# A change to a kernel

A Trainium2 kernel in raw Bass. Each change is traced through the code before it is run; then its result is given, and at the end why.

## The inputs

From the reference program:

~~~python
kernel_name = 'mk_flamingo_gated_d2_seqx_r8_b98d10'
~~~

The reference program's inputs, by name, type and shape:

~~~text
x: float32 [32, 128, 128]
ctx_1024: float32 [32, 128, 128]
g_xattn: float32 [2]
g_ffn: float32 [2]
L0_xattn_Wq: float32 [128, 128]
L0_xattn_bq: float32 [128]
L0_xattn_Wk: float32 [128, 128]
L0_xattn_bk: float32 [128]
L0_xattn_Wv: float32 [128, 128]
L0_xattn_bv: float32 [128]
L0_xattn_Wo: float32 [128, 128]
L0_xattn_bo: float32 [128]
L0_ffn_ln_scale: float32 [128]
L0_ffn_ln_bias: float32 [128]
L0_ffn_attn_w: float32 [128, 128]
L0_ffn_attn_b: float32 [128]
L0_ffn_gate_w: float32 [8, 128]
L0_ffn_w1: float32 [8, 128, 512]
L0_ffn_b1: float32 [8, 512]
L0_ffn_w2: float32 [8, 512, 128]
L0_ffn_b2: float32 [8, 128]
L0_ffn_next_w: float32 [128, 128]
L0_ffn_next_b: float32 [128]
L1_xattn_Wq: float32 [128, 1024]
L1_xattn_Wk: float32 [128, 1024]
L1_xattn_Wv: float32 [128, 1024]
L1_xattn_Wo: float32 [1024, 128]
L1_xattn_bo: float32 [128]
L1_ffn_router_w: float32 [8, 128]
L1_ffn_gate_w: float32 [8, 352, 128]
L1_ffn_up_w: float32 [8, 352, 128]
L1_ffn_down_w: float32 [8, 128, 352]
~~~

## The kernel

This version passes the check below. Parts that the changes do not touch are left out, as marked.

~~~python
from contextlib import ExitStack
import numpy as np
import concourse.bass as bass
from concourse import mybir
ALU = mybir.AluOpType
ACT = mybir.ActivationFunctionType
# ... lines 7 to 12 stand in the diff
PAIRS = B // 2
H = 16
D0 = P // H
G = 32
HD1 = 64
E = 8
H0 = 4
I1 = 352
CHUNKS = ((0, 128), (128, 128), (256, 96))
EPS = 1e-5
# ... lines 23 to 28 stand in the diff
    for n, (lhsT, rhs) in enumerate(pairs):
        last = nc.tensor.matmul(out, lhsT, rhs, start=start and n == 0, stop=stop and n == len(pairs) - 1,
                                skip_group_check=True)
# ... lines 32 to 34 left out
def load_and_prepare(nc, ctx, A, k):
    def sb(name, shape, dt=F32):
        return ctx.enter_context(nc.sbuf_tensor(name, shape, dt))
    k.x_sb = sb("x_sb", [P, B + AHEAD, ROW])
# ... lines 39 to 41 left out
    k.ident = sb("ident", [P, P])
# ... lines 43 to 65 left out
    k.up_hi = sb("up_hi", [P, E, I1], F16)
# ... lines 67 to 74 stand in the diff
    with ExitStack() as tmp:
        def tb(name, shape, dt=F32):
            return tmp.enter_context(nc.sbuf_tensor(name, shape, dt))
        def sem(name):
            return tmp.enter_context(nc.semaphore(name))
        small = tb("small", [P, 6, P])
        big = tb("big", [P, 3, H * HD1])
# ... lines 82 to 88 stand in the diff
        gu = tb("gu", [P, 2, 3, E, P])
        down = k.cT[:, :, :, :].rearrange("p a b n -> p (a b n)").bitcast(F32)[:, 0:E * I1].rearrange("p (e i) -> p e i", e=E)
        banks = [tmp.enter_context(nc.psum_tensor(f"setup_bank{n}", [P, 512], F32)) for n in range(8)]
        small_landed, big_landed, gu_landed = sem("small_landed"), sem("big_landed"), sem("gu_landed")
        g_landed, tg_ready, zeroed, const_ready = sem("g_landed"), sem("tg_ready"), sem("zeroed"), sem("const_ready")
        moved_ready, evacuated = sem("moved_ready"), sem("evacuated")
        split_hi, numbered, centred = sem("split_hi"), sem("numbered"), sem("centred")
# ... lines 96 to 111 left out
        for c, (c0, rows) in enumerate(CHUNKS):
# ... lines 113 to 123 left out
        total = {}
        with nc.Block() as block:
            @block.sync
            def _(sp):
                def load(dst, src, landed):
                    sp.dma_start(dst, src).then_inc(landed, 16)
                    total[landed.name] = total.get(landed.name, 0) + 16
                def on_all(v):
                    return v.rearrange("(a n) -> a n", a=1).broadcast_to([P, v.shape[0]])
                load(k.gates[:, 0:2], on_all(A["g_xattn"]), g_landed)
                load(k.gates[:, 2:4], on_all(A["g_ffn"]), g_landed)
                for n, name in enumerate(("L0_xattn_Wq", "L0_xattn_Wk", "L0_xattn_Wv", "L0_xattn_Wo",
                                          "L0_ffn_attn_w", "L0_ffn_next_w")):
# ... lines 137 to 144 stand in the diff
                for n, name in enumerate(("L1_xattn_Wq", "L1_xattn_Wk", "L1_xattn_Wv")):
                    load(big[:, n, :], A[name], big_landed)
                load(wo1[:, :, :], A["L1_xattn_Wo"].rearrange("(j p) n -> p j n", p=P), big_landed)
                for w, name in enumerate(("L1_ffn_gate_w", "L1_ffn_up_w")):
                    for c, (c0, rows) in enumerate(CHUNKS):
                        load(gu[0:rows, w, c, :, :], A[name][:, c0:c0 + rows, :].rearrange("e i h -> i e h"), gu_landed)
                load(down, A["L1_ffn_down_w"].rearrange("e h i -> h e i"), gu_landed)
                def column(v):
# ... lines 153 to 168 left out
            @block.gpsimd
            def _(pool):
                nc.gpsimd.memset(k.ident[:, :], 0.0).then_inc(zeroed, 1)
                nc.gpsimd.memset(k.stack_sel[:, :, :, :, :], 0.0).then_inc(zeroed, 1)
# ... lines 173 to 180 stand in the diff
                nc.gpsimd.affine_select(out=k.ident[:, :], in_=k.ident[:, :], compare_op=ALU.not_equal, fill=1.0,
                                        base=0, pattern=[[-1, P]], channel_multiplier=1).then_inc(const_ready, 1)
                nc.gpsimd.affine_select(out=k.pick_head[:, :, :], in_=k.pick_head[:, :, :], compare_op=ALU.not_equal,
                                        fill=1.0, base=0, pattern=[[-1, H], [0, P]], channel_multiplier=1)\
                    .then_inc(const_ready, 1)
                for n, copies in enumerate((slice(0, 4, 2), slice(1, 4, 2), slice(0, 2), slice(2, 4))):
                    part = k.stack_sel[:, n, :, copies, :]
                    nc.gpsimd.affine_select(out=part, in_=part, compare_op=ALU.not_equal, fill=1.0, base=0,
                                            pattern=[[-D0, H], [0, 2], [-1, D0]], channel_multiplier=1)\
                        .then_inc(const_ready, 1)
            @block.scalar
            def _(act):
                act.wait_ge(g_landed, 32)
                nc.scalar.activation(k.tg[:, :], k.gates[:, :], ACT.Tanh).then_inc(tg_ready, 1)
# ... lines 195 to 258 left out
    R = 4
    with ExitStack() as ctx:
        def sb(name, shape, dt=F32):
            return ctx.enter_context(nc.sbuf_tensor("l0_" + name, shape, dt))
        def sem(name):
            return ctx.enter_context(nc.semaphore("l0_" + name))
        carrier = sb("carrier", [P, 3])
        taker = sb("taker", [P, 2])
# ... lines 267 to 270 left out
        bias_row = sb("bias_row", [P, P])
# ... lines 272 to 280 left out
        sums = sb("sums", [P, 4 * P])
# ... lines 282 to 293 left out
        def row(t, n):
            return t[:, bass.ds(n, 1), 0:P].rearrange("p a n -> p (a n)")
# ... lines 296 to 307 left out
                def statistics(n, w):
                    nc.vector.bn_stats(bn[:, w, :], row(k.x_sb, n)).then_inc(bn_done, 1)
                    alone(nc, dve, carrier, bn_done, n + 1)
                    nc.vector.bn_aggr(stats[:, w, :], bn[:, w, :]).then_inc(stats_ready, 1)
                def transposed_lo(n):
                    dve.wait_ge(T_hi_ready, 2 * n + 2)
                    nc.vector.tensor_tensor(T_lo[:, :], front_bank[:, 0:P], T_hi[:, :], ALU.subtract).then_inc(T_lo_ready, 1)
                    nc.vector.tensor_tensor(row(k.cT_lo, n), front_bank[:, P:2 * P], row(k.cT_hi, n), ALU.subtract).then_inc(T_lo_ready, 1)
# ... lines 316 to 328 left out
                def maxima(n, r):
                    dve.wait_ge(scored, R * n + r + 1)
                    nc.vector.tensor_reduce(neg_max[:, 4 * r:4 * r + 4], score_bank[r][:, :].rearrange("p (j n) -> p j n", j=4),
                                            AX.X, ALU.max, negate=True).then_inc(max_ready, 1)
                def maxima_out(n):
                    dve.wait_ge(maxT_moved, n + 1)
                    nc.vector.tensor_copy(neg_maxT[0:H, :], misc_bank[0:H, P:2 * P]).then_inc(maxT_ready, 1)
# ... lines 336 to 575 left out
        def sb(name, shape, dt=F32):
            return ctx.enter_context(nc.sbuf_tensor("f0_" + name, shape, dt))
        def sem(name):
            return ctx.enter_context(nc.semaphore("f0_" + name))
# ... lines 580 to 583 left out
        var = sb("var", [P, 2, 2])
# ... lines 585 to 597 left out
        def row(n):
            return k.x_sb[:, bass.ds(n, 1), 0:P].rearrange("p a n -> p (a n)")
# ... lines 600 to 733 left out
def second_attention(nc, k):
    Q = 4
    with ExitStack() as ctx:
        def sb(name, shape, dt=F32):
            return ctx.enter_context(nc.sbuf_tensor("l1_" + name, shape, dt))
# ... lines 739 to 745 stand in the diff
        xn = sb("xn", [P, 2, P])
        bias_row = sb("bias_row", [P, P])
# ... lines 748 to 752 left out
        neg_max = sb("neg_max", [P, H])
# ... lines 754 to 770 stand in the diff
            return t[:, bass.ds(n, 1), 0:P].rearrange("p a n -> p (a n)")
        with nc.Block() as block:
            @block.vector
            def _(dve):
# ... lines 775 to 779 left out
                nc.vector.tensor_scalar(bias_row[:, :], k.bo[:, 1, :], k.tg[:, 1:2], None, ALU.mult).then_inc(primed, 1)
                nc.vector.memset(taker[:, :], 0.0).then_inc(summed, 4)
                nc.vector.memset(acc[:, :, :], 0.0).then_inc(x_done, 2)
# ... lines 783 to 788 stand in the diff
                    nc.vector.bn_aggr(stats[:, w, :], bn[:, w, :]).then_inc(stats_ready, 1)
                def transposed_lo(n):
                    dve.wait_ge(T_hi_ready, n + 1)
                    nc.vector.tensor_tensor(T_lo[:, :], tz_bank[:, 0:P], T_hi[:, :], ALU.subtract).then_inc(T_lo_ready, 1)
                def y_lo(n, w, q):
# ... lines 794 to 797 left out
                def maxima(n, w, q):
                    dve.wait_ge(scored, Q * n + q + 1)
                    nc.vector.tensor_reduce(neg_max[:, Q * q:Q * q + Q], a_ring(w, q)[:, :].rearrange("p (h n) -> p h n", h=Q),
                                            AX.X, ALU.max, negate=True).then_inc(max_ready, 1)
                def maxima_out(n, w):
                    dve.wait_ge(maxT_moved, n + 1)
                    nc.vector.tensor_copy(neg_maxT[0:H, :], a_ring(w, Q)[0:H, 0:P]).then_inc(maxT_ready, 1)
                def sums(n, w, m):
                    O = pv_bank[m % 2][:, 0:2 * (P + 1)].rearrange("p (h n) -> p h n", h=2)
                    dve.wait_ge(pv_done, 8 * n + m + 1)
                    nc.vector.reciprocal(inv[:, 2 * m:2 * m + 2], O[:, :, P]).then_inc(inv_ready, 1)
# ... lines 809 to 815 stand in the diff
                            nc.vector.tensor_scalar(total, O[:, h, 0:P], inv[:, j:j + 1], None, ALU.mult).then_inc(summed, 1)
                            continue
                        if m:
# ... lines 819 to 824 stand in the diff
                for q in range(Q):
                    y_lo(0, 0, q)
# ... lines 827 to 848 stand in the diff
                pool.wait_ge(summed, 4)
# ... lines 850 to 867 stand in the diff
                nc.scalar.activation(carrier[:, 2:3], carrier[:, 0:1], ACT.Exp).then_inc(exp_done, 2)
                def transposed_hi(n):
                    act.wait_ge(T_moved, n + 1)
                    nc.scalar.activation(T_hi[:, :], tz_bank[:, 0:P], ACT.Copy).then_inc(T_hi_ready, 1)
# ... lines 872 to 895 left out
            def _(pe):
# ... lines 897 to 930 left out
                def transpose_maxima(n, w):
                    pe.wait_ge(max_ready, Q * n + Q)
                    nc.tensor.transpose(a_ring(w, Q)[0:H, 0:P], neg_max[:, :], k.ident[:, :]).then_inc(maxT_moved, 1)
                def score_by_key(n, w, q):
# ... lines 935 to 940 left out
                                         start=h == 0, stop=False, skip_group_check=True)
# ... lines 942 to 951 stand in the diff
                    last.then_inc(pv_done, 1)
                transpose(0, 0, wait=False)
                for q in range(Q):
                    project_x(0, 0, q, wait=False)
                    project_context(0, 0, q)
# ... lines 957 to 1121 stand in the diff
    with ExitStack() as ctx:
        def sb(name, shape, dt=F32):
            return ctx.enter_context(nc.sbuf_tensor("f1_" + name, shape, dt))
        def sem(name):
            return ctx.enter_context(nc.semaphore("f1_" + name))
        rows = sb("rows", [P, TILES + 2 * U, ROW])
# ... lines 1128 to 1130 left out
        var = sb("var", [P, U])
# ... lines 1132 to 1140 left out
        taker = sb("taker", [P, 2 + U])
        token = sb("token", [P, U], mybir.dt.uint32)
        t_bank, *bank = [ctx.enter_context(nc.psum_tensor(f"f1_bank{n}", [P, 512], F32)) for n in range(1 + 2 * U)]
# ... lines 1144 to 1146 left out
        (primed, landed, bn_done, stats_ready, var_ready, rstd_ready, hn_ready, T_moved, T_hi_ready, T_lo_ready, gate_done, up_done,
         silu_ready, hid_ready, hidT_moved, hidT_ready, down_done, token_ready, result_ready, result_free, stored) = map(sem, names)
        PIECES = ((P, slice(0, 2)), (CHUNKS[2][1], slice(2, 3)))
        def row(n):
            return rows[:, bass.ds(n, 1), 0:P].rearrange("p a n -> p (a n)")
        with nc.Block() as block:
# ... lines 1153 to 1170 stand in the diff
                    for v in range(U):
                        nc.vector.bn_aggr(stats[:, v, :], bn[:, v, :]).then_inc(stats_ready, 1)
                    dve.wait_ge(stats_ready, U * i + U)
                    nc.vector.tensor_scalar(var[:, :], stats[:, :, 1], EPS, None, ALU.add).then_inc(var_ready, 1)
                def normalised(i):
                    dve.wait_ge(rstd_ready, i + 1)
                    for v in range(U):
                        nc.vector.tensor_scalar(hn[:, v, :], row(U * i + v), stats[:, v, 0:1], rstd[:, v:v + 1],
                                                ALU.subtract, ALU.mult).then_inc(hn_ready, 1)
                def transposed_lo(i):
                    dve.wait_ge(T_hi_ready, i + 1)
                    nc.vector.tensor_tensor(T_lo[:, :], t_bank[:, 0:U * P], T_hi[:, :], ALU.subtract).then_inc(T_lo_ready, 1)
# ... lines 1183 to 1297 left out
def build(nc, A, out):
    with ExitStack() as ctx:
        k = Setup()
        load_and_prepare(nc, ctx, A, k)
# ... lines 1302 to 1308 stand in the diff
          'L0_ffn_w1', 'L0_ffn_b1', 'L0_ffn_w2', 'L0_ffn_b2', 'L0_ffn_next_w', 'L0_ffn_next_b', 'L1_xattn_Wq', 'L1_xattn_Wk',
# ... lines 1310 to 1323 left out
~~~

## The check

Each version is built for the chip and then run in the instruction-level simulator with its race detector on. The run must end, and the outputs must be finite and agree with the reference within bounds. A version can fail by a data race, a semaphore race, a deadlock, NaN or inf, wrong values, a read of memory that it has not written, or a refusal by the build. The simulator fills memory that was never written with NaN and refuses most reads of bytes that still belong to an earlier tile.

## Change 1, to the kernel above

~~~diff
--- before.py
+++ after.py
@@ -7,6 +7,7 @@
 F32 = mybir.dt.float32
 F16 = mybir.dt.float16
 BF16 = mybir.dt.bfloat16
+I32 = mybir.dt.int32
 AX = mybir.AxisListType
 P = 128
 B = 32
@@ -23,6 +24,9 @@
 TILES = B + E - 1
 AHEAD = 8
 TILES_STEP = 3
+LISTED = TILES + 2 * TILES_STEP
+REGION = B * P + P
+CONSTS = 3 + 3 * E + TILES_STEP
 ROW = P + 4
 def both_products(nc, out, pairs, start=True, stop=True):
     last = None
@@ -67,8 +71,10 @@
     k.up_lo = sb("up_lo", [P, E, I1], F16)
     k.downT = sb("downT", [P, 3, E, P])
     k.routerT = sb("routerT", [P, E])
-    k.tile_expert = sb("tile_expert", [1, TILES // TILES_STEP], mybir.dt.int32)
-    k.sorted_rows = nc.dram_tensor("sorted_rows", ((TILES + 6) * P, ROW), F32, kind="Internal").ap()
+    k.tile_expert = sb("tile_expert", [1, TILES // TILES_STEP], I32)
+    k.tile_row = sb("tile_row", [1, LISTED], I32)
+    k.empty_row = sb("empty_row", [P, ROW])
+    k.expert_rows = nc.dram_tensor("expert_rows", (E * REGION + (LISTED - B) * P, ROW), F32, kind="Internal").ap()
     k.rows_cleared = ctx.enter_context(nc.semaphore("rows_cleared"))
     k.x_landed = ctx.enter_context(nc.semaphore("x_landed"))
     k.ffn0_landed = ctx.enter_context(nc.semaphore("ffn0_landed"))
@@ -82,7 +88,6 @@
         bigT = tb("bigT", [P, 3, 8, P])
         wo1 = tb("wo1", [P, 8, P])
         numbers = tb("numbers", [P, B], mybir.dt.int32)
-        empty_row = tb("empty_row", [P, ROW])
         router = tb("router", [E, P])
         router_c = tb("router_c", [E, P])
         router_bn = tb("router_bn", [E, 8])
@@ -137,8 +142,8 @@
                     load(small[:, n, :], A[name], small_landed)
                 load(router[:, :], A["L1_ffn_router_w"], small_landed)
                 sp.wait_ge(zeroed, 9)
-                sp.dma_start(k.sorted_rows.rearrange("(j p) w -> p j w", p=P),
-                             empty_row[:, :].rearrange("p (a w) -> p a w", a=1).broadcast_to([P, TILES + 6, ROW])).then_inc(k.rows_cleared, 16)
+                sp.dma_start(k.expert_rows[E * REGION:, :].rearrange("(j p) w -> p j w", p=P),
+                             k.empty_row[:, :].rearrange("p (a w) -> p a w", a=1).broadcast_to([P, LISTED - B, ROW])).then_inc(k.rows_cleared, 16)
                 for b0 in range(0, B, 8):
                     load(k.x_sb[:, b0:b0 + 8, 0:P], A["x"][b0:b0 + 8].rearrange("b t d -> t b d"), k.x_landed)
                     load(k.ctx_sb[:, b0:b0 + 8, :], A["ctx_1024"][b0:b0 + 8].rearrange("b t d -> t b d"), k.x_landed)
@@ -173,8 +178,8 @@
                 nc.gpsimd.memset(k.pick_head[:, :, :], 0.0).then_inc(zeroed, 1)
                 nc.gpsimd.memset(k.x_sb[:, B:B + AHEAD, :], 0.0).then_inc(zeroed, 1)
                 nc.gpsimd.memset(k.x_sb[:, 0:B, P:ROW], 0.0).then_inc(zeroed, 1)
-                nc.gpsimd.memset(empty_row[:, 0:P], 0.0).then_inc(zeroed, 1)
-                nc.gpsimd.memset(empty_row[:, P:ROW], float(B * P)).then_inc(zeroed, 1)
+                nc.gpsimd.memset(k.empty_row[:, 0:P], 0.0).then_inc(zeroed, 1)
+                nc.gpsimd.memset(k.empty_row[:, P:ROW], float(B * P)).then_inc(zeroed, 1)
                 nc.gpsimd.iota(numbers[:, :], pattern=[[P, B]], base=0, channel_multiplier=1).then_inc(zeroed, 1)
                 nc.gpsimd.memset(k.ctx_sb[:, B:B + 3, :], 0.0).then_inc(zeroed, 1)
                 pool.wait_ge(zeroed, 9)
@@ -739,7 +744,7 @@
         def sem(name):
             return ctx.enter_context(nc.semaphore("l1_" + name))
         carrier = sb("carrier", [P, 3])
-        taker = sb("taker", [P, 2])
+        taker = sb("taker", [P, 8])
         bn = sb("bn", [P, 2, 6])
         stats = sb("stats", [P, 2, 2])
         work = sb("work", [P, 2, 4])
@@ -754,17 +759,50 @@
         neg_maxT = sb("neg_maxT", [P, P], BF16)
         probs = sb("probs", [P, H, P])
         inv = sb("inv", [P, H])
-        acc = sb("acc", [P, 2, P])
+        acc = sb("acc", [P, 2, ROW])
+        rows = sb("rows", [P, 2, ROW])
+        rowsT = sb("rowsT", [P, 2, P])
+        logits = sb("logits", [P, 2, E])
+        best = sb("best", [P, 2])
+        equal = sb("equal", [P, 2, E])
+        less8 = sb("less8", [P, E])
+        first = sb("first", [P, 2])
+        onehot = sb("onehot", [P, 2, E], BF16)
+        before = sb("before", [P, P], BF16)
+        ones = sb("ones", [P, P], BF16)
+        ranks = sb("ranks", [P, 3, E])
+        place = sb("place", [P, 2, E])
+        slot = sb("slot", [P, 2])
+        slot_i = sb("slot_i", [P, 2], mybir.dt.uint32)
+        region = sb("region", [P, E])
+        ends = sb("ends", [P, E])
+        tiles_i = sb("tiles_i", [1, E], I32)
+        tiles = sb("tiles", [1, E])
+        upto = sb("upto", [1, 2, 4 + E])
+        skip = sb("skip", [1, E])
+        tile_no_i = sb("tile_no_i", [1, LISTED, E], I32)
+        tile_no = sb("tile_no", [1, LISTED, E])
+        passed = sb("passed", [1, LISTED, E])
+        skipped = sb("skipped", [1, LISTED, E])
+        owner = sb("owner", [1, LISTED])
+        offset = sb("offset", [1, LISTED])
+        digit = sb("digit", [1, TILES_STEP])
+        digits = sb("digits", [1, LISTED // TILES_STEP, TILES_STEP])
+        code = sb("code", [1, LISTED // TILES_STEP])
+        ends_i = sb("ends_i", [1, E], I32)
         tz_bank, y_bank = (ctx.enter_context(nc.psum_tensor(f"l1_{name}", [P, 512], F32)) for name in ("tz", "y"))
         a_bank, b_bank, pv_bank = (
             [ctx.enter_context(nc.psum_tensor(f"l1_{name}{n}", [P, 512], F32)) for n in range(2)]
             for name in ("a", "b", "pv"))
         names = ("primed bn_done stats_ready norm_step xn_ready bias_added T_moved T_hi_ready T_lo_ready y_done Y_hi_ready "
                  "Y_lo_ready z_done Z_ready scored max_ready maxT_moved maxT_ready shifted exp_done pv_done inv_ready "
-                 "summed x_done").split()
+                 "summed x_done consts ones_ready rowsT_moved rowsT_ready routed chosen chose ranked placing slots_ready scattered "
+                 "tiling ends_ready filled").split()
         (primed, bn_done, stats_ready, norm_step, xn_ready, bias_added, T_moved, T_hi_ready, T_lo_ready, y_done, Y_hi_ready,
          Y_lo_ready, z_done, Z_ready, scored, max_ready, maxT_moved, maxT_ready, shifted, exp_done, pv_done, inv_ready,
-         summed, x_done) = map(sem, names)
+         summed, x_done, consts, ones_ready, rowsT_moved, rowsT_ready, routed, chosen, chose, ranked, placing, slots_ready, scattered,
+         tiling, ends_ready, filled) = map(sem, names)
+        SIDE = 2 * (P + 1)
         def a_ring(w, unit):
             return a_bank[(w * (Q + 1) + unit) % 2]
         def row(t, n):
@@ -783,6 +821,15 @@
                 dve.wait_ge(primed, 6)
                 dve.wait_ge(summed, 4)
                 dve.wait_ge(x_done, 2)
+                nc.vector.memset(ones[:, :], 1.0).then_inc(consts, 1)
+                nc.vector.memset(upto[:, :, 0:4], 0.0).then_inc(consts, 1)
+                for e in range(E):
+                    nc.vector.memset(less8[:, e:e + 1], float(e - E)).then_inc(consts, 1)
+                    nc.vector.memset(region[:, e:e + 1], float(e * REGION)).then_inc(consts, 1)
+                    nc.vector.memset(ends[:, e:e + 1], float(e * REGION)).then_inc(consts, 1)
+                for n in range(TILES_STEP):
+                    nc.vector.memset(digit[:, n:n + 1], float(E ** n)).then_inc(consts, 1)
+                dve.wait_ge(consts, CONSTS)
                 def statistics(n, w):
                     nc.vector.bn_stats(bn[:, w, :], row(k.x_sb, n)).then_inc(bn_done, 1)
                     alone(nc, dve, carrier, bn_done, n + 1)
@@ -809,7 +856,7 @@
                     if m == 0:
                         dve.wait_ge(bias_added, n + 1)
                     dve.wait_ge(inv_ready, 8 * n + m + 1)
-                    for h, total in enumerate((row(k.x_sb, n), acc[:, w, :])):
+                    for h, total in enumerate((row(k.x_sb, n), acc[:, w, 0:P])):
                         j = 2 * m + h
                         if m == 0 and h == 1:
                             dve.wait_ge(x_done, n + 1)
@@ -819,6 +866,51 @@
                             dve.wait_ge(summed, 16 * n + j + 3)
                         nc.vector.scalar_tensor_tensor(out=total, in0=O[:, h, 0:P], scalar=inv[:, j:j + 1], in1=total,
                                                        op0=ALU.mult, op1=ALU.add).then_inc(summed, 1)
+                def rows_transposed(j, v, sums=None):
+                    dve.wait_ge(rowsT_moved, 2 * j + v + 1)
+                    if sums is not None:
+                        dve.wait_ge(pv_done, sums)
+                    nc.vector.tensor_copy(rowsT[:, v, :], pv_bank[v][:, SIDE:SIDE + P]).then_inc(rowsT_ready, 1)
+                def logits_out(j, sums=None):
+                    dve.wait_ge(routed, j + 1)
+                    if sums is not None:
+                        dve.wait_ge(pv_done, sums)
+                    nc.vector.tensor_copy(logits[:, :, :].rearrange("p v e -> p (v e)"), pv_bank[0][:, SIDE:SIDE + 2 * E]).then_inc(chosen, 1)
+                def each(t):
+                    return t.rearrange("p (v a) -> p v a", a=1).broadcast_to([P, 2, E])
+                def both(t):
+                    return t.rearrange("p (a e) -> p a e", a=1).broadcast_to([P, 2, E])
+                def choose(j, part):
+                    dve.wait_ge(chosen, 4 * j + part + 1)
+                    if part == 0:
+                        nc.vector.tensor_reduce(best[:, :], logits[:, :, :], AX.X, ALU.max).then_inc(chosen, 1)
+                    elif part == 1:
+                        nc.vector.tensor_tensor(equal[:, :, :], logits[:, :, :], each(best[:, :]), ALU.is_equal).then_inc(chosen, 1)
+                    elif part == 2:
+                        nc.vector.tensor_tensor(equal[:, :, :], equal[:, :, :], both(less8[:, :]), ALU.mult).then_inc(chosen, 1)
+                def chosen_out(j, part):
+                    if part == 0:
+                        dve.wait_ge(chosen, 4 * j + 4)
+                        nc.vector.tensor_reduce(first[:, :], equal[:, :, :], AX.X, ALU.min).then_inc(chose, 1)
+                    else:
+                        dve.wait_ge(chose, 2 * j + 1)
+                        nc.vector.tensor_tensor(onehot[:, :, :], both(less8[:, :]), each(first[:, :]), ALU.is_equal).then_inc(chose, 1)
+                def ranks_out(j, sums=None):
+                    dve.wait_ge(ranked, j + 1)
+                    if sums is not None:
+                        dve.wait_ge(pv_done, sums)
+                    nc.vector.tensor_copy(ranks[:, :, :].rearrange("p v e -> p (v e)"), pv_bank[0][:, SIDE:SIDE + 3 * E]).then_inc(placing, 1)
+                def put(j, part):
+                    dve.wait_ge(placing, 5 * j + part + 1)
+                    if part == 0:
+                        nc.vector.tensor_tensor(place[:, :, :], ranks[:, 0:2, :], both(ends[:, :]), ALU.add).then_inc(placing, 1)
+                    elif part == 1:
+                        nc.vector.tensor_tensor(place[:, :, :], place[:, :, :], onehot[:, :, :], ALU.mult).then_inc(placing, 1)
+                    elif part == 2:
+                        nc.vector.tensor_reduce(slot[:, :], place[:, :, :], AX.X, ALU.add).then_inc(placing, 1)
+                    elif part == 3:
+                        nc.vector.tensor_copy(slot_i[:, :], slot[:, :]).then_inc(slots_ready, 1)
+                        nc.vector.tensor_tensor(ends[:, :], ends[:, :], ranks[:, 2, :], ALU.add).then_inc(placing, 1)
                 statistics(0, 0)
                 statistics(1, 1)
                 transposed_lo(0)
@@ -827,22 +919,101 @@
                     maxima(0, 0, q)
                 maxima_out(0, 0)
                 transposed_lo(1)
-                with dve.Fori(0, PAIRS) as i:
+                def step(n, u, route=None):
+                    f, w, j = n + 1, 1 - u, route
+                    for q in range(Q):
+                        y_lo(f, w, q)
+                        if q:
+                            for h in range(2):
+                                if j is not None and u == 0:
+                                    if q == 1:
+                                        rows_transposed(j, h, 8 * n + h + 1)
+                                    elif (q, h) == (2, 0):
+                                        logits_out(j, 8 * n + 3)
+                                    elif q == 2:
+                                        choose(j, 0)
+                                    else:
+                                        choose(j, 1 + h)
+                                elif j is not None:
+                                    if (q, h) == (1, 0):
+                                        ranks_out(j, 8 * n + 1)
+                                    elif q == 1:
+                                        put(j, 0)
+                                    elif q == 2:
+                                        put(j, 1 + h)
+                                    elif h == 0:
+                                        put(j, 3)
+                                sums(n, u, 2 * q - 2 + h)
+                        else:
+                            dve.wait_ge(xn_ready, n + 1)
+                            statistics(n + 2, u)
+                        maxima(f, w, q)
+                    transposed_lo(f + 1)
+                    maxima_out(f, w)
+                    if j is not None and u == 0:
+                        chosen_out(j, 0)
+                    sums(n, u, 2 * Q - 2)
+                    if j is not None and u == 0:
+                        chosen_out(j, 1)
+                    sums(n, u, 2 * Q - 1)
+                step(0, 0)
+                step(1, 1)
+                with dve.Fori(1, PAIRS) as i:
                     for u in range(2):
-                        n, f, w = 2 * i + u, 2 * i + u + 1, 1 - u
-                        for q in range(Q):
-                            y_lo(f, w, q)
-                            if q:
-                                sums(n, u, 2 * q - 2)
-                                sums(n, u, 2 * q - 1)
-                            else:
-                                dve.wait_ge(xn_ready, n + 1)
-                                statistics(n + 2, u)
-                            maxima(f, w, q)
-                        transposed_lo(f + 1)
-                        maxima_out(f, w)
-                        sums(n, u, 2 * Q - 2)
-                        sums(n, u, 2 * Q - 1)
+                        step(2 * i + u, u, i - 1)
+                j = PAIRS - 1
+                for v in range(2):
+                    rows_transposed(j, v)
+                logits_out(j)
+                for part in range(3):
+                    choose(j, part)
+                for part in range(2):
+                    chosen_out(j, part)
+                ranks_out(j)
+                for part in range(4):
+                    put(j, part)
+                done = [0]
+                def then(ins):
+                    done[0] += 1
+                    ins.then_inc(tiling, 1)
+                    dve.wait_ge(tiling, done[0])
+                dve.wait_ge(placing, 5 * PAIRS)
+                nc.vector.tensor_copy(ends_i[:, :], ends[0:1, :]).then_inc(ends_ready, 1)
+                then(nc.vector.scalar_tensor_tensor(out=tiles_i[:, :], in0=ends[0:1, :], scalar=float(P - 1), in1=region[0:1, :],
+                                                    op0=ALU.add, op1=ALU.subtract))
+                then(nc.vector.tensor_scalar(tiles_i[:, :], tiles_i[:, :], 7, None, ALU.arith_shift_right))
+                then(nc.vector.tensor_copy(tiles[:, :], tiles_i[:, :]))
+                nc.vector.tensor_copy(tile_no[:, :, :], tile_no_i[:, :, :]).then_inc(ends_ready, 1)
+                nc.vector.tensor_scalar(skip[:, :], tiles[:, :], float(-P), float(REGION), ALU.mult, ALU.add).then_inc(ends_ready, 1)
+                then(nc.vector.tensor_copy(upto[:, 0, 4:4 + E], tiles[:, :]))
+                for n in range(3):
+                    old, new, d = upto[:, n % 2], upto[:, 1 - n % 2], 2 ** n
+                    then(nc.vector.tensor_tensor(new[:, 4:4 + E], old[:, 4:4 + E], old[:, 4 - d:4 - d + E], ALU.add))
+                over_tiles = lambda t: t.rearrange("p (a e) -> p a e", a=1).broadcast_to([1, LISTED, E])
+                dve.wait_ge(ends_ready, 3)
+                then(nc.vector.tensor_tensor(passed[:, :, :], over_tiles(upto[:, 1, 4:4 + E]), tile_no[:, :, :], ALU.is_le))
+                nc.vector.tensor_tensor(skipped[:, :, :], passed[:, :, :], over_tiles(skip[:, :]), ALU.mult).then_inc(ends_ready, 1)
+                then(nc.vector.tensor_reduce(owner[:, :], passed[:, :, :], AX.X, ALU.add))
+                dve.wait_ge(ends_ready, 4)
+                nc.vector.tensor_reduce(offset[:, :], skipped[:, :, :], AX.X, ALU.add).then_inc(ends_ready, 1)
+                then(nc.vector.scalar_tensor_tensor(out=digits[:, :, :], in0=owner[:, :].rearrange("p (s n) -> p s n", n=TILES_STEP), scalar=float(E - 1),
+                                                    in1=digit[:, :].rearrange("p (a n) -> p a n", a=1).broadcast_to([1, LISTED // TILES_STEP, TILES_STEP]),
+                                                    op0=ALU.min, op1=ALU.mult))
+                dve.wait_ge(ends_ready, 5)
+                nc.vector.scalar_tensor_tensor(out=k.tile_row[:, :], in0=tile_no[:, :, 0], scalar=float(P), in1=offset[:, :],
+                                               op0=ALU.mult, op1=ALU.add).then_inc(ends_ready, 1)
+                then(nc.vector.tensor_reduce(code[:, :], digits[:, :, :], AX.X, ALU.add))
+                then(nc.vector.scalar_tensor_tensor(out=k.tile_expert[:, :], in0=code[:, 1:TILES // TILES_STEP + 1], scalar=float(E ** TILES_STEP),
+                                                    in1=code[:, 0:TILES // TILES_STEP], op0=ALU.mult, op1=ALU.add))
+                dve.wait_ge(ends_ready, 6)
+            @block.sync
+            def _(sp):
+                sp.wait_ge(ends_ready, 1)
+                _, rows_from = nc.values_load_multi_w_load_instructions(ends_i[:, :], [mybir.EngineType.SP], min_val=0,
+                                                                        max_val=(E - 1) * REGION + B * P)
+                for start in rows_from:
+                    sp.dma_start(k.expert_rows[bass.ds(start, P), :], k.empty_row[:, :]).then_inc(filled, 16)
+                sp.wait_ge(filled, 16 * E)
             @block.gpsimd
             def _(pool):
                 pool.wait_ge(primed, 6)
@@ -850,18 +1021,47 @@
                 def normal(n, w):
                     pool.wait_ge(stats_ready, n + 1)
                     normalise(nc, pool, stats[:, w, :], row(k.x_sb, n), xn[:, w, :], work[:, w, :], norm_step, 3 * n).then_inc(xn_ready, 1)
+                nc.gpsimd.memset(before[:, :], 1.0).then_inc(ones_ready, 1)
+                nc.gpsimd.iota(tile_no_i[:, :, :], pattern=[[1, LISTED], [0, E]], base=0, channel_multiplier=0).then_inc(consts, 1)
+                pool.wait_ge(ones_ready, 1)
+                nc.gpsimd.affine_select(out=before[:, :], in_=before[:, :], compare_op=ALU.is_gt, fill=0.0, base=0,
+                                        pattern=[[1, P]], channel_multiplier=-1).then_inc(ones_ready, 1)
+                def take(column, semaphore, value):
+                    pool.wait_ge(semaphore, value)
+                    nc.gpsimd.tensor_tensor(taker[:, column:column + 1], taker[:, 0:1], taker[:, 0:1], ALU.add)
+                def bias(n, column):
+                    take(column, xn_ready, n + 1)
+                    nc.gpsimd.tensor_tensor(row(k.x_sb, n), row(k.x_sb, n), bias_row[:, :], ALU.add).then_inc(bias_added, 1)
+                def scatter(j):
+                    take(1, slots_ready, j + 1)
+                    for v in range(2):
+                        nc.gpsimd.indirect_dma_start(k.expert_rows[:, :], bass.IndirectOffsetOnAxis(slot_i[:, v:v + 1], 0),
+                                                     rows[:, v, :], None).then_inc(scattered, 16)
+                def rows_out(n, u, j=None):
+                    if j is not None:
+                        take(2, scattered, 32 * j + 32)
+                    take(6 + u, summed, 16 * n + 20)
+                    nc.gpsimd.tensor_tensor(rows[:, u, :].rearrange("p (a n) -> p a n", a=1), k.x_sb[:, bass.ds(n, 1), :],
+                                            acc[:, u, :].rearrange("p (a n) -> p a n", a=1), ALU.add).then_inc(x_done, 1)
+                def pair(i, j=None):
+                    bias(2 * i, 4)
+                    pool.wait_ge(T_moved, 2 * i + 1)
+                    normal(2 * i + 2, 0)
+                    bias(2 * i + 1, 5)
+                    pool.wait_ge(T_moved, 2 * i + 2)
+                    normal(2 * i + 3, 1)
+                    if j is not None:
+                        scatter(j)
+                    rows_out(2 * i, 0, j)
+                    rows_out(2 * i + 1, 1)
                 normal(0, 0)
                 normal(1, 1)
-                with pool.Fori(0, PAIRS) as i:
-                    for u in range(2):
-                        n = 2 * i + u
-                        pool.wait_ge(xn_ready, n + 1)
-                        nc.gpsimd.tensor_tensor(row(k.x_sb, n), row(k.x_sb, n), bias_row[:, :], ALU.add).then_inc(bias_added, 1)
-                        pool.wait_ge(T_moved, n + 1)
-                        normal(n + 2, u)
-                        pool.wait_ge(summed, 16 * n + 20)
-                        nc.gpsimd.tensor_tensor(taker[:, 1:2], taker[:, 0:1], taker[:, 0:1], ALU.add)
-                        nc.gpsimd.tensor_tensor(row(k.x_sb, n), row(k.x_sb, n), acc[:, u, :], ALU.add).then_inc(x_done, 1)
+                pair(0)
+                pool.wait_ge(k.rows_cleared, 16)
+                with pool.Fori(1, PAIRS) as i:
+                    pair(i, i - 1)
+                scatter(PAIRS - 1)
+                pool.wait_ge(scattered, 16 * B)
             @block.scalar
             def _(act):
                 act.wait_ge(primed, 6)
@@ -942,10 +1142,30 @@
                     last = both_products(nc, out[:, :], [(row(c, n), y[:, w, Q * q:Q * q + Q, :].rearrange("p h n -> p (h n)"))
                                                          for c, y in ((k.cT_hi, Y_hi), (k.cT_hi, Y_lo), (k.cT_lo, Y_hi))], start=False)
                     last.then_inc(shifted, 1)
-                def weigh(n, w, m):
+                def route_transpose(j, v):
+                    pe.wait_ge(x_done, 2 * j + v + 3)
+                    nc.tensor.transpose(pv_bank[v][:, SIDE:SIDE + P], rows[:, v, 0:P], k.ident[:, :]).then_inc(rowsT_moved, 1)
+                def route_logits(j):
+                    pe.wait_ge(rowsT_ready, 2 * j + 2)
+                    for v in range(2):
+                        last = nc.tensor.matmul(pv_bank[0][:, SIDE + v * E:SIDE + v * E + E], rowsT[:, v, :], k.routerT[:, :], start=True, stop=True)
+                    last.then_inc(routed, 1)
+                def route_ranks(j):
+                    pe.wait_ge(chose, 2 * j + 2)
+                    for v, parts in enumerate(([(before, 0)], [(before, 1), (ones, 0)], [(ones, 0), (ones, 1)])):
+                        last = both_products(nc, pv_bank[0][:, SIDE + v * E:SIDE + v * E + E], [(t[:, :], onehot[:, u, :]) for t, u in parts])
+                    last.then_inc(ranked, 1)
+                def weigh(n, w, m, route=None):
                     if m % 2 == 0:
                         pe.wait_ge(exp_done, Q * n + m // 2 + 3)
                     pe.wait_ge(summed, 16 * n + 2 * m + 2)
+                    if route is not None:
+                        if w == 0 and m < 2:
+                            route_transpose(route, m)
+                        elif w == 0 and m == 2:
+                            route_logits(route)
+                        elif w == 1 and m == 0:
+                            route_ranks(route)
                     for h in range(2):
                         last = nc.tensor.matmul(pv_bank[m % 2][:, h * (P + 1):(h + 1) * (P + 1)], probs[:, 2 * m + h, :],
                                                 Z[:, w, 2 * m + h, :], start=True, stop=True)
@@ -957,165 +1177,34 @@
                     score_by_query(0, 0, q, wait=False)
                 transpose_maxima(0, 0)
                 transpose(1, 1)
-                with pe.Fori(0, PAIRS) as i:
+                def step(n, u, route=None):
+                    f, w = n + 1, 1 - u
+                    for q in range(Q):
+                        project_x(f, w, q)
+                        score_by_key(n, u, q)
+                        if q == 1:
+                            pe.wait_ge(Z_ready, Q * n + Q)
+                        if q:
+                            weigh(n, u, 2 * q - 2, route)
+                        project_context(f, w, q)
+                        if q:
+                            weigh(n, u, 2 * q - 1, route)
+                        score_by_query(f, w, q)
+                    transpose(f + 1, u)
+                    weigh(n, u, 2 * Q - 2)
+                    weigh(n, u, 2 * Q - 1)
+                    transpose_maxima(f, w)
+                step(0, 0)
+                step(1, 1)
+                pe.wait_ge(consts, CONSTS)
+                pe.wait_ge(ones_ready, 2)
+                with pe.Fori(1, PAIRS) as i:
                     for u in range(2):
-                        n, f, w = 2 * i + u, 2 * i + u + 1, 1 - u
-                        for q in range(Q):
-                            project_x(f, w, q)
-                            score_by_key(n, u, q)
-                            if q == 1:
-                                pe.wait_ge(Z_ready, Q * n + Q)
-                            if q:
-                                weigh(n, u, 2 * q - 2)
-                            project_context(f, w, q)
-                            if q:
-                                weigh(n, u, 2 * q - 1)
-                            score_by_query(f, w, q)
-                        transpose(f + 1, u)
-                        weigh(n, u, 2 * Q - 2)
-                        weigh(n, u, 2 * Q - 1)
-                        transpose_maxima(f, w)
-def route(nc, k):
-    N = 4
-    STEPS = B // N
-    BE = B * E
-    LISTED = TILES // TILES_STEP * 8
-    with ExitStack() as ctx:
-        def sb(name, shape, dt=F32):
-            return ctx.enter_context(nc.sbuf_tensor("r_" + name, shape, dt))
-        def sem(name):
-            return ctx.enter_context(nc.semaphore("r_" + name))
-        xs = sb("xs", [P, 2, N, P])
-        xT = sb("xT", [P, 2, N * P])
-        best = sb("best", [P, B])
-        equal = sb("equal", [P, B, E])
-        less8 = sb("less8", [P, E])
-        first = sb("first", [P, B])
-        onehot = sb("onehot", [P, B, E], BF16)
-        before = sb("before", [P, P], BF16)
-        ones = sb("ones", [P, P], BF16)
-        totals = sb("totals", [P, B, E])
-        runs = sb("runs", [P, 2, 16 + B, E])
-        tiles_i = sb("tiles_i", [P, E], mybir.dt.int32)
-        tiles = sb("tiles", [P, E])
-        ends = sb("ends", [P, 2, 4 + E])
-        place = sb("place", [P, B, E])
-        slot = sb("slot", [P, B])
-        slot_i = sb("slot_i", [P, B], mybir.dt.uint32)
-        tile_no = sb("tile_no", [1, LISTED, E])
-        tile_no_i = sb("tile_no_i", [1, LISTED, E], mybir.dt.int32)
-        passed = sb("passed", [1, LISTED, E])
-        digit = sb("digit", [1, 8])
-        packed = sb("packed", [1, LISTED // 8])
-        owner = sb("owner", [1, LISTED])
-        bank = [ctx.enter_context(nc.psum_tensor(f"r_bank{n}", [P, 512], F32)) for n in range(5)]
-        names = "primed ones_ready copied T_moved xT_ready routed chose ranked step slots_ready scattered".split()
-        primed, ones_ready, copied, T_moved, xT_ready, routed, chose, ranked, step, slots_ready, scattered = map(sem, names)
-        with nc.Block() as block:
-            @block.scalar
-            def _(act):
-                with act.Fori(0, STEPS // 2) as i:
-                    for w in range(2):
-                        act.wait_ge(T_moved, 2 * i + w + 1)
-                        nc.scalar.activation(xs[:, w, :, :], k.x_sb[:, bass.ds(2 * N * i + N * w, N), 0:P], ACT.Copy).then_inc(copied, 1)
-            @block.tensor
-            def _(pe):
-                pe.wait_ge(primed, 18)
-                logits = bank[4][:, 0:BE]
-                with pe.Fori(0, STEPS // 2) as i:
-                    for w in range(2):
-                        pe.wait_ge(copied, 2 * i + w + 1)
-                        pe.wait_ge(xT_ready, 2 * i + w + 1)
-                        for u in range(N):
-                            last = nc.tensor.transpose(bank[w][:, u * P:u * P + P], xs[:, w, u, :], k.ident[:, :])
-                        last.then_inc(T_moved, 1)
-                    for w in range(2):
-                        pe.wait_ge(xT_ready, 2 * i + w + 3)
-                        for u in range(N):
-                            last = nc.tensor.matmul(bank[4][:, bass.ds((2 * N * i + N * w + u) * E, E)], xT[:, w, u * P:u * P + P],
-                                                    k.routerT[:, :], start=True, stop=True)
-                        last.then_inc(routed, 1)
-                pe.wait_ge(chose, 1)
-                pe.wait_ge(ones_ready, 2)
-                oh = onehot[:, :, :].rearrange("p b e -> p (b e)")
-                nc.tensor.matmul(bank[2][:, 0:BE], before[:, :], oh, start=True, stop=True).then_inc(ranked, 1)
-                nc.tensor.matmul(bank[3][:, 0:BE], ones[:, :], oh, start=True, stop=True).then_inc(ranked, 1)
-            @block.gpsimd
-            def _(pool):
-                nc.gpsimd.memset(before[:, :], 1.0).then_inc(ones_ready, 1)
-                nc.gpsimd.iota(tile_no_i[:, :, :].rearrange("p (s n) e -> p s n e", n=8), pattern=[[TILES_STEP, TILES // TILES_STEP], [1, 8], [0, E]], base=0, channel_multiplier=0).then_inc(primed, 1)
-                pool.wait_ge(ones_ready, 1)
-                nc.gpsimd.affine_select(out=before[:, :], in_=before[:, :], compare_op=ALU.is_gt, fill=0.0, base=0,
-                                        pattern=[[1, P]], channel_multiplier=-1).then_inc(ones_ready, 1)
-                pool.wait_ge(slots_ready, 1)
-                pool.wait_ge(k.rows_cleared, 16)
-                for b in range(B):
-                    nc.gpsimd.indirect_dma_start(k.sorted_rows[:, :], bass.IndirectOffsetOnAxis(slot_i[:, b:b + 1], 0),
-                                                 k.x_sb[:, b, :], None).then_inc(scattered, 16)
-                pool.wait_ge(scattered, 16 * B)
-            @block.vector
-            def _(dve):
-                nc.vector.memset(ones[:, :], 1.0).then_inc(primed, 1)
-                for n in range(8):
-                    nc.vector.memset(digit[:, n:n + 1], float(E ** n) if n < 2 * TILES_STEP else 0.0).then_inc(primed, 1)
-                for e in range(E):
-                    nc.vector.memset(less8[:, e:e + 1], float(e - E)).then_inc(primed, 1)
-                nc.vector.memset(runs[:, :, 0:16, :], 0.0).then_inc(T_moved, 1)
-                nc.vector.memset(ends[:, :, 0:4], 0.0).then_inc(T_moved, 1)
-                nc.vector.memset(first[:, 0:1], 0.0).then_inc(xT_ready, 2)
-                with dve.Fori(0, STEPS // 2) as i:
-                    for w in range(2):
-                        dve.wait_ge(T_moved, 2 * i + w + 3)
-                        nc.vector.tensor_copy(xT[:, w, :], bank[w][:, :]).then_inc(xT_ready, 1)
-                steps = [0]
-                def then(ins):
-                    steps[0] += 1
-                    ins.then_inc(step, 1)
-                    dve.wait_ge(step, steps[0])
-                def over(t, axis):
-                    return t.rearrange("p (a e) -> p a e", a=1).broadcast_to([P, B, E]) if axis == 1 else \
-                        t.rearrange("p (b a) -> p b a", a=1).broadcast_to([P, B, E])
-                dve.wait_ge(routed, STEPS)
-                dve.wait_ge(primed, 18)
-                logits = bank[4][:, 0:BE].rearrange("p (b e) -> p b e", b=B)
-                then(nc.vector.tensor_reduce(best[:, :], logits, AX.X, ALU.max))
-                then(nc.vector.tensor_tensor(equal[:, :, :], logits, over(best[:, :], 2), ALU.is_equal))
-                then(nc.vector.tensor_tensor(place[:, :, :], equal[:, :, :], over(less8[:, :], 1), ALU.mult))
-                then(nc.vector.tensor_reduce(first[:, :], place[:, :, :], AX.X, ALU.min))
-                nc.vector.tensor_tensor(onehot[:, :, :], over(less8[:, :], 1), over(first[:, :], 2), ALU.is_equal).then_inc(chose, 1)
-                dve.wait_ge(ranked, 2)
-                dve.wait_ge(chose, 1)
-                nc.vector.tensor_copy(totals[:, :, :], bank[3][:, 0:BE].rearrange("p (b e) -> p b e", b=B)).then_inc(chose, 1)
-                then(nc.vector.tensor_copy(runs[:, 0, 16:16 + B, :], bank[3][:, 0:BE].rearrange("p (b e) -> p b e", b=B)))
-                for n in range(5):
-                    old, new, d = runs[:, n % 2], runs[:, 1 - n % 2], 2 ** n
-                    then(nc.vector.tensor_tensor(new[:, 16:16 + B, :], old[:, 16:16 + B, :], old[:, 16 - d:16 - d + B, :], ALU.add))
-                run = runs[:, 1]
-                then(nc.vector.tensor_scalar(tiles_i[:, :], run[:, 16 + B - 1, :], float(P - 1), None, ALU.add))
-                then(nc.vector.tensor_scalar(tiles_i[:, :], tiles_i[:, :], 7, None, ALU.arith_shift_right))
-                then(nc.vector.tensor_copy(tiles[:, :], tiles_i[:, :]))
-                then(nc.vector.tensor_copy(ends[:, 0, 4:4 + E], tiles[:, :]))
-                for n in range(3):
-                    old, new, d = ends[:, n % 2], ends[:, 1 - n % 2], 2 ** n
-                    then(nc.vector.tensor_tensor(new[:, 4:4 + E], old[:, 4:4 + E], old[:, 4 - d:4 - d + E], ALU.add))
-                end = ends[:, 1, 4:4 + E]
-                then(nc.vector.tensor_tensor(tiles[:, :], end, tiles[:, :], ALU.subtract))
-                then(nc.vector.tensor_scalar(tiles[:, :], tiles[:, :], float(P), None, ALU.mult))
-                then(nc.vector.tensor_tensor(totals[:, :, :], run[:, 16:16 + B, :], totals[:, :, :], ALU.subtract))
-                then(nc.vector.tensor_tensor(place[:, :, :], totals[:, :, :], over(tiles[:, :], 1), ALU.add))
-                then(nc.vector.tensor_tensor(place[:, :, :], bank[2][:, 0:BE].rearrange("p (b e) -> p b e", b=B), place[:, :, :], ALU.add))
-                then(nc.vector.tensor_tensor(place[:, :, :], place[:, :, :], onehot[:, :, :], ALU.mult))
-                then(nc.vector.tensor_reduce(slot[:, :], place[:, :, :], AX.X, ALU.add))
-                nc.vector.tensor_copy(slot_i[:, :], slot[:, :]).then_inc(slots_ready, 1)
-                then(nc.vector.tensor_copy(tile_no[:, :, :], tile_no_i[:, :, :]))
-                ends_all = end[0:1, :].rearrange("p (a e) -> p a e", a=1).broadcast_to([1, LISTED, E])
-                then(nc.vector.tensor_tensor(passed[:, :, :], ends_all, tile_no[:, :, :], ALU.is_le))
-                then(nc.vector.tensor_reduce(owner[:, :], passed[:, :, :], AX.X, ALU.add))
-                then(nc.vector.tensor_scalar(owner[:, :], owner[:, :], float(E - 1), None, ALU.min))
-                by_step = owner[:, :].rearrange("p (s n) -> p s n", n=8)
-                then(nc.vector.tensor_tensor(by_step, by_step, digit[:, :].rearrange("p (a n) -> p a n", a=1).broadcast_to([1, LISTED // 8, 8]), ALU.mult))
-                then(nc.vector.tensor_reduce(packed[:, :], by_step, AX.X, ALU.add))
-                then(nc.vector.tensor_copy(k.tile_expert[:, :], packed[:, :]))
+                        step(2 * i + u, u, i - 1)
+                for v in range(2):
+                    route_transpose(PAIRS - 1, v)
+                route_logits(PAIRS - 1)
+                route_ranks(PAIRS - 1)
 def second_ffn(nc, k, out):
     U = TILES_STEP
     STEPS = TILES // U
@@ -1153,18 +1242,21 @@
             @block.sync
             def _(sp):
                 with sp.Fori(0, STEPS + 2) as i:
-                    sp.wait_ge(landed, 16 * (i + 1))
-                    sp.dma_start(rows[:, bass.ts(i, U), :],
-                                 k.sorted_rows[bass.ts(i, U * P), :].rearrange("(j p) w -> p j w", p=P)).then_inc(landed, 16)
+                    _, starts = nc.values_load_multi_w_load_instructions(k.tile_row[0:1, bass.ts(i, U)], [mybir.EngineType.SP], min_val=0,
+                                                                         max_val=E * REGION + (LISTED - B - 1) * P)
+                    sp.wait_ge(landed, 16 * U * (i + 1))
+                    for v in range(U):
+                        sp.dma_start(rows[:, bass.ds(U * i + v, 1), :].rearrange("p a w -> p (a w)"),
+                                     k.expert_rows[bass.ds(starts[v], P), :]).then_inc(landed, 16)
             @block.vector
             def _(dve):
                 nc.vector.memset(carrier[:, 0:2], 0.0).then_inc(primed, 1)
-                nc.vector.memset(var[:, :], 1.0).then_inc(landed, 16)
+                nc.vector.memset(var[:, :], 1.0).then_inc(landed, 16 * U)
                 nc.vector.memset(half[:, :], -0.5).then_inc(result_ready, U)
                 dve.wait_ge(primed, 1)
-                dve.wait_ge(landed, 16)
+                dve.wait_ge(landed, 16 * U)
                 def statistics(i):
-                    dve.wait_ge(landed, 16 * (i + 2))
+                    dve.wait_ge(landed, 16 * U * (i + 2))
                     for v in range(U):
                         nc.vector.bn_stats(bn[:, v, :], row(U * i + v)).then_inc(bn_done, 1)
                     alone(nc, dve, carrier, bn_done, U * i + U)
@@ -1302,7 +1394,6 @@
         first_attention(nc, k)
         first_ffn(nc, k)
         second_attention(nc, k)
-        route(nc, k)
         second_ffn(nc, k, out.rearrange("b t d -> (b t) d"))
 _NAMES = ['x', 'ctx_1024', 'g_xattn', 'g_ffn', 'L0_xattn_Wq', 'L0_xattn_bq', 'L0_xattn_Wk', 'L0_xattn_bk', 'L0_xattn_Wv',
           'L0_xattn_bv', 'L0_xattn_Wo', 'L0_xattn_bo', 'L0_ffn_ln_scale', 'L0_ffn_ln_bias', 'L0_ffn_attn_w', 'L0_ffn_attn_b',
~~~

### Trace

1. Hunks in order.
   - Names `I32`, `LISTED` = 39+6 = 45, `REGION` = 4224, `CONSTS` = 3+24+3 = 30.
   - `sorted_rows` becomes `expert_rows` with 8·4224+13·128 = 35456 rows. `tile_row` and a lasting `empty_row` are added, and only the tail region is cleared.
   - `second_attention`: `taker` has 8 columns, `acc` is ROW wide, there are many small buffers and 14 new semaphores, and side columns 258 up of `pv_bank` are used.
   - DVE gets constants, routing pieces between `sums`, a peeled first pair and a tail. SP gets fills. Pool gets reordered pairs and scatters. PE gets `route_*` calls and a tail.
   - `route` is removed. `second_ffn` loads three dynamic tiles per step, with `landed` scaled by U.

2. Constants. DVE increments `consts` 1+1+24+3 = 29 times and Pool's iota once, giving 30. DVE and PE wait for the full total. Pool reaches the iota after `primed` and `summed` 4, both raised before DVE waits. No cycle. `before` gets 2 increments of `ones_ready`, and PE waits for 2.

3. Pool order, middle pair i.
   - `normal(2i+3)` needs `stats_ready` from DVE step 2i+1, q=0. Can DVE reach it without `rows_out(2i)`? Step 2i, m=0 waits `x_done` 2i+1, which is `rows_out(2i-2)` from the previous pair. Step 2i+1 waits 2i+2, which is `rows_out(2i-1)`. Both are earlier.
   - `scatter(i-1)` waits `slots_ready` i, given at step 2i+1, q=3, which needs no later Pool work. No deadlock.

4. Reuse of `rows` and `slot_i`. `rows_out(2i)` waits `scattered` 32(i-1)+32, the full sum of all DMAs issued so far, so the shared semaphore is safe. The PE transposes of the old rows precede weigh 7 of step 2i, and `summed` 16·2i+20 covers that. `slot_i` is next rewritten in step 2i+3, after DVE has seen `x_done` from `rows_out(2i)`. Ordered.

5. In-loop PSUM, step n=2i.
   - `weigh(n,0,m)` waits `summed` 16n+2m+2, meaning sums m-2 are complete; only then comes `route_transpose(j,m)` into `pv_bank[m]`. DVE's `rows_transposed` waits `rowsT_moved` and `pv_done` 8n+h+1, so PE is out of the bank.
   - `route_logits` waits both `rowsT_ready`, then uses bank 0 after sums 0.
   - `logits_out` waits `routed` and `pv_done` 8n+3. The next write of bank 0, m=4, waits for sums 2, issued after that copy on the strict-FIFO VectorE.
   - `route_ranks` at n=2i+1, m=0 waits `summed` 16n+2, so sums 6 of the previous step are done. The loop is bank-safe.

6. Counts. `chosen` gives four per pair, and `chosen_out` waits 4j+4. `chose` gives two. `placing` gives five (ranks, three puts, ends). The readers of `slot` and `ends` wait on the right value each time. Each accumulation pair in `route_ranks` finishes before the next start in that bank, so cleared has_written bits (the Trainium skill, PSUM page) cost nothing.

7. The tail outside the loop, PE. After step 31 (i=15, u=1) PE ends with weigh 6, weigh 7, `transpose_maxima(32, 0)`, then `route_transpose(15, 0)`.
   - Its only wait is `pe.wait_ge(x_done, 2 * j + v + 3)` = 33. `x_done` starts at 2, and `rows_out(30)` makes it 33. `rows_out(30)` waits `scattered` 480 and `summed` 16·30+20 = 500, the end of step 30. Nothing about step 31's last sums.
   - Inside the loop the `summed` wait in `weigh` protected the bank. Here no such wait stands in front.

8. What does DVE do then? At the end of step 31: `transposed_lo(33)`, `maxima_out(32)` with `dve.wait_ge(maxT_moved, n + 1)` = 33, then `sums(31,1,6)` reading `pv_bank[0]` columns 0..257, then sums 7. `maxT_moved` 33 is raised by the `transpose_maxima` directly before the tail transpose. So sums 6 can only begin after that point, and PE may go straight on to write `pv_bank[0][:, 258:386]`.
   - Could `x_done` 33 imply sums 6? Pool's `scatter(14)` needs `slots_ready` 15, from put(14,3) ahead of sums 4 of step 31; the rest of the chain is DMA completion and step 30's sums. No edge.
   - v=1 waits 34, from `rows_out(31)`, which waits `summed` 516 = all sums. Only bank 0 with v=0 is open.
   - The bytes are disjoint, but bank and quadrants are equal. The Trainium skill's PSUM page says a TensorE write and a VectorE read of one bank and quadrant at once raise PSUM_COLLISION, disjoint columns included. Whether they really meet in time depends on two scatters (a few µs) against DVE's sums 4, 5, maxima and copies, which are of similar length.

9. Remaining tail. DVE's `rows_transposed(15, v)` follows its own sums 7; logits, ranks and puts are chained by `routed`, `chose` and `ranked`. `then` counts are sequential. `ends_ready` reaches 3, 4, 5, 6 in issue order on one engine.

10. Arithmetic. For tile t of expert e, the row is 128t plus the sum over passed experts of (4224-128·tiles), which is e·4224+128(t-start). Past all experts, t=44 with at least 32 tiles gives at most 33792+1536 = 35328, equal to `max_val`, and +128 = 35456, the tensor's end. The scan ends in `upto[:,1]` after three swaps. `tile_expert` = code[s]+512·code[s+1], six digits as before, exact in fp32.

11. Fills. SP waits only `ends_ready` 1, so fills can overlap the last scatter. Fill e covers [ends, ends+128), at most (e+1)·4224. Scatter slots lie below `ends`, so actual rows are disjoint; only a whole-tensor view of the indirect write would object. Every partial tile is padded, and the region after 33792 is cleared with 13 tiles.

12. `second_ffn`: the memset gives `landed` 48, each step adds 48, SP waits 48(i+1) and DVE 48(i+2). The last index slice is 42..44 of 45. Any other `landed` waits lie in left-out lines. The extra SBUF is about 10 KiB; the total cannot be formed.

13. Weighing. Values, counts and loop waits close. The one opening is the tail `route_transpose(15, 0)` against `sums(31,1,6)` on `pv_bank[0]`, with no semaphore between them; the fills beside the scatter are a weaker second. A detector working from order or bank overlap should report the first. The forecast is a data race in the form of a PSUM bank conflict, with some chance that timing or byte-level checking hides it.

Verdict before the run: it fails with a data race (chance of passing: 36 in 100).

### Result

The version failed with a data race.

~~~text
PsumBankConflict: PSUM bank conflict (core 0): PE WRITE(l1_pv0) and the earlier DVE READ(l1_pv0) both use PSUM bank 6, partitions 0-31, and nothing orders them: the earlier instruction is DVE instruction #2523 and engine PE is only synchronized with DVE instructions through #2518.
Prior Instruction I-3713 : DVE TensorScalarPtr wait:S[l1_summed]>=R[DVE_tmp_3710] out=[dt.float32@l1_acc_set+132:[[264, 128], [1, 128]]] in=[dt.float32@l1_pv0_set+129:[[512, 128], [1, 128]], dt.float32@l1_inv_set+13:[[16, 128], [1, 1]], dt.float32@l1_acc_set+132:[[264, 128], [1, 128]]] op0=AluOpType.mult reverse0=False op1=AluOpType.add reverse1=False apply_transpose=False is_tensor_scalar_addr=False is_scalar_tensor_tensor=True is_tensor_tensor_scan=False negate_second_output=False  update:S[l1_summed]++1
Current Instruction I-5091 :  PE Matmult wait:S[l1_x_done]>=33 out=[dt.float32@l1_pv0_set+258:[[512, 128], [1, 128]]] in=[dt.float32@ident_set:[[128, 128], [1, 128]], dt.float32@l1_rows_set:[[264, 128], [1, 128]]] start_tensor_calc=True stop_tensor_calc=True is_transpose=True tile_size=(128, 128) tile_position=(0, 0)  update:S[l1_rowsT_moved]++1
~~~

## Trying a fix

Trace step 8 found this fault. The DVE read of `l1_pv0_set+129` with `inv+13` is `sums(31, 1, 6)`, h=1; the PE write at +258, waiting on `l1_x_done` 33, is the tail's `route_transpose(15, 0)`. The tail needs its own `summed` wait.

~~~diff
--- before.py
+++ after.py
@@ -1202,4 +1202,5 @@
                     for u in range(2):
                         step(2 * i + u, u, i - 1)
+                pe.wait_ge(summed, 16 * B + 4)
                 for v in range(2):
                     route_transpose(PAIRS - 1, v)
~~~

`summed` starts at 4 and gains 16 per step over 32 steps, so 516 covers every read that `sums` makes of both banks. DVE reaches 516 before it waits for the tail's `rowsT_moved`, so no cycle arises. What remains is what the first fault may have hidden: the fills beside the last scatter in one DRAM tensor, the dynamic loads, and left-out lines of `second_ffn`. Passing is more likely than not. Chance of passing: 72 in 100.

The patched version passed the check.

The run confirms the order that was missing, in the simulator; the patched version was not run on a chip. The patch cures the fault and keeps the whole change. It gives up a small overlap: `summed` 514 already covers the last read of `pv_bank[0]`, so at 516 the first tail transpose also waits for `sums(31, 1, 7)`. `pe.wait_ge(summed, 16 * B + 2)` there would be enough, since `x_done` 34 guards bank 1; that was not run.

## Why change 1 failed

The deciding rule, in the message and on the Trainium skill's PSUM page, is that two engines on one bank and quadrant need an order even at disjoint columns. In the printed lines of the kernel before the change these columns are not used, and the separate `route` had banks of its own. The page reports PSUM_COLLISION and wrong read data when such accesses overlap, so a chip would be harmed whenever the timing meets.

The trace in hindsight. Steps 7 and 8 decided it. Recounted: `x_done` 2 + 31 = 33 after `rows_out(30)`; `scattered` 32·14 + 32 = 480; `summed` 4 + 16·32 = 516; `consts` 29 + 1 = 30. Step 8's doubt whether timing would hide the pair is settled: the checker judges order. Step 11's weaker suspicion, fills overlapping the last scatter, stands unchanged in the patched version, so the checker accepts it there. Step 12 left the other `landed` waits and the SBUF total open, because those lines are left out; the pass settles both for the simulator and the build.

To carry over. When a pipelined loop's side work is repeated in a tail after the loop, list the waits that guarded each shared PSUM bank inside the loop body and check that a wait before the tail's access, directly or through a chain over other engines, orders it after the last iteration's accesses by other engines to that bank in the same quadrants, disjoint columns included.
